# A change to a kernel

A Trainium2 kernel in raw Bass. Each change is traced through the code before it is run; then its result is given, and at the end why.

## The inputs

The reference program's inputs, by name, type and shape:

~~~text
x: float32 [12500, 16]
src: int32 [412500]
dst: int32 [412500]
edge_attr_8: float32 [412500, 8]
edge_weight1: float32 [412500, 1]
L0_gnn_edge_w: float32 [3, 8, 256]
L0_gnn_edge_b: float32 [3, 256]
L0_gnn_root_w: float32 [3, 16, 16]
L0_gnn_root_b: float32 [3, 16]
L0_gnn_bn_gamma: float32 [2, 16]
L0_gnn_bn_beta: float32 [2, 16]
L0_gnn_pred_w: float32 [16, 16]
L0_gnn_pred_b: float32 [16]
L1_gnn_W: float32 [16, 16]
L1_gnn_b: float32 [16]
~~~

## The kernel

This version passes the check below. Parts that the changes do not touch are left out, as marked.

~~~python
import numpy as np
import concourse.bass as bass
from concourse import mybir
from contextlib import ExitStack
F32, BF16, F16, I32 = mybir.dt.float32, mybir.dt.bfloat16, mybir.dt.float16, mybir.dt.int32
F32R = mybir.dt.float32r
ALU = mybir.AluOpType
ACT = mybir.ActivationFunctionType
AX = mybir.AxisListType
P = 128
N, D, EF, E, LAYERS = 12500, 16, 8, 412500, 3
FB = EF + 1
ROW = FB * D
ZONES = 4
NEAR = 25
NB = ZONES * NEAR
LANES = N // NB
DIGITS = P - LANES
NPAD = NB * P
T = 26
CHUNKS = 124
STREAM = T * CHUNKS
EPAD = P * STREAM
SLOTS = 2
GB = 5
GROUPS = NB // GB
CW = ROW + D
PER_BANK = 512 // CW
TP_CONV, TP_MAX = 11, 12
TP_KEYS = max(TP_CONV, TP_MAX)
TH = -(-TP_CONV // 2)
LOTS = ((0, TH), (TH, TP_CONV))
TRIO = 3
PIECES = [[(k, min(TRIO, b - a - k)) for k in range(0, b - a, TRIO)] for a, b in LOTS]
HALF = 64
DEEP = TRIO * D
LOT = HALF + DEEP
BANKS = 4
HEAD = 4
ROW_SLOTS = 5
W0, W1, W2 = 104, 64, 62
KEY_LOADS = 3
LOOK = 2 * GB
LOOKS = NB // LOOK
FOUND = GB * W2
PE_EDGES = TP_KEYS * P
FAR = 2.0 ** 90
BIG = 1.5e38
ROUND = 1.5 * 2.0 ** 23
LN_EPS = BN_EPS = 1e-5
# ... lines 51 to 55 left out
    def __init__(self, sem):
        self.sem, self.n = sem, 0
def build(nc, io):
    ctx = ExitStack()
    def sb(name, shape, dt=F32):
        return ctx.enter_context(nc.sbuf_tensor(name, shape, dt))
    def sem(name):
        return Count(ctx.enter_context(nc.semaphore(name)))
    def slots(make, name, *a):
        return [make(f"{name}{s}", *a) for s in range(SLOTS)]
    with ctx:
        conv_table = nc.dram_tensor("conv_table", (NPAD, ROW), F32, kind="Internal").ap()
        max_table = nc.dram_tensor("max_table", (NPAD, D), F32, kind="Internal").ap()
        scanned = nc.dram_tensor("scanned", (EPAD, D), F32, kind="Internal").ap()
        key_rows = nc.dram_tensor("key_rows", (1 + DIGITS, CHUNKS, PE_EDGES), F16, kind="Internal").ap()
# ... lines 71 to 73 left out
        scanned_rows = scanned.rearrange("(p t) c -> p (t c)", p=P)
        src = sb("src", [P, STREAM], I32)
        same = sb("same", [P, STREAM], BF16)
        same_first = sb("same_first", [P, CHUNKS])
        x = sb("x_res", [P, NB, D])
        h = sb("h", [P, NB, D])
        agg = sb("agg", [P, NB, D])
        root = sb("root", [P, NB, D])
        tmp = sb("tmp", [P, NB, D])
        ident = sb("ident", [P, P])
        ones = sb("ones", [P, P])
        lanes = sb("lanes", [P, P])
        conv_w = sb("conv_w", [GB * D + 1, GB * CW])
        lin_w = sb("lin_w", [GB * D + 1, 2, GB * D])
        gamma = sb("gamma", [P, LAYERS - 1, D])
        beta = sb("beta", [P, LAYERS - 1, D])
        ends_i = sb("ends_i", [P, NB], I32)
        rank = sb("rank", [P, 3, NB])
        rank_i = sb("rank_i", [P, NB], I32)
        node_id = sb("node_id", [P, NB])
        row_first = sb("row_first", [W0, 1])
        row_level = sb("row_level", [W0, LOOKS])
        digits = [sb(f"digits{k}", [W0, W1 + 1], BF16) for k in range(2)]
        edge_w = sb("edge_w", [LOT, TRIO * ROW])
        stat = sb("stat", [P, NB])
        stat2 = sb("stat2", [P, NB])
# ... lines 100 to 112 left out
        carry_hi = sb("carry_hi", [P, NB, D])
        idx = slots(sb, "idx", [P, T], I32)
        G = slots(sb, "gathered", [P, T, ROW])
        attr_pair = sb("attr_pair", [P, SLOTS * T * EF])
        attr = [attr_pair[:, s * T * EF:(s + 1) * T * EF].rearrange("p (t f) -> p t f", f=EF) for s in range(SLOTS)]
        attr1 = [attr_pair[:, s * T:(s + 1) * T] for s in range(SLOTS)]
        pe_attr = slots(sb, "pe_attr", [P, TP_CONV, FB])
        msg_flat = sb("msg", [P, 448])
        msg = msg_flat[:, 0:D * T].rearrange("p (d t) -> p d t", t=T)
        flags = slots(sb, "flags", [P, D, T], BF16)
        run_pair = sb("run_pair", [P, SLOTS, T, D])
        run = [run_pair[:, s, :, :] for s in range(SLOTS)]
        parts = [sb(f"part{k}", [P, ZONES * NEAR, D], F32R) for k in range(2)]
        zone_lane = sb("zone_lane", [P, ZONES])
        hot_line = sb("hot_line", [P, 2])
        key_pair = sb("key_pair", [P, SLOTS, PE_EDGES], F16)
        keys = [key_pair[:, s, :] for s in range(SLOTS)]
        apart = slots(sb, "apart", [P, PE_EDGES], F16)
        hot_key = slots(sb, "hot_key", [P, ZONES, PE_EDGES], F32R)
        xe = slots(sb, "xe", [P, 2 * LOT])
        xeT = sb("xeT", [LOT, P])
        dst = G[1][:, :, :].rearrange("p t c -> p (t c)")[:, 0:STREAM].bitcast(I32)
        pe_src, pe_tmp = (t[0:CHUNKS, :, :].rearrange("p b d -> p (b d)")[:, 0:PE_EDGES].bitcast(I32)
                          for t in (agg, tmp))
        hs = slots(sb, "hs", [P, GB * D + 1])
        hT = slots(sb, "hT", [GB * D + 1, P])
        rows = slots(sb, "rows", [P, GB, ROW])
        g_rows = G[1][:, 0:3 * GB, :]
        row_slots = rows + [g_rows[:, k * GB:(k + 1) * GB, :] for k in range(3)]
        g_words = [g[:, :, :].rearrange("p t c -> p (t c)").bitcast(I32) for g in G]
        run_words = run_pair[:, :, :, :].rearrange("p s t d -> p (s t d)").bitcast(I32)
        found_places = [g_words[0][:, k * FOUND:(k + 1) * FOUND] for k in range(12)]
        found_places += [run_words[:, k * FOUND:(k + 1) * FOUND] for k in range(2)]
        found_places += [msg_flat[:, 0:FOUND].bitcast(I32), g_words[1][:, STREAM:STREAM + FOUND]]
        TAIL = len(found_places)
        found_places += [g_words[1][:, STREAM - k * FOUND:STREAM - (k - 1) * FOUND] for k in range(1, 4)]
        found = [found_places[g % len(found_places)].rearrange("p (b w) -> p b w", w=W2) for g in range(GROUPS)]
        look_flat = key_pair[:, :, :].rearrange("p s e -> p (s e)").bitcast(I32)
# ... lines 151 to 154 left out
        pT = [ctx.enter_context(nc.psum_tensor(f"pT{s}", [P, 512], F32)) for s in range(SLOTS)]
        pY = [ctx.enter_context(nc.psum_tensor(f"pY{s}", [P, 3, 512], F32)) for s in range(SLOTS)]
        pE = pY[0]
        pA = pT[1]
        pG = [b[:, 0:NEAR * D] for b in (pY[0][:, 2, :], pY[1][:, 0, :], pY[1][:, 1, :], pY[1][:, 2, :])]
        s_first = sem("s_first")
        s_x = sem("s_x")
        s_dst = sem("s_dst")
        s_in = sem("s_in")
        s_w = sem("s_w")
        s_init = sem("s_init")
        s_free = slots(sem, "s_free")
        s_idx = slots(sem, "s_idx")
        s_run = slots(sem, "s_run")
        s_scan = slots(sem, "s_scan")
        s_flags = slots(sem, "s_flags")
        s_runfree = sem("s_runfree")
        s_step = sem("s_step")
# ... lines 173 to 180 left out
        s_tr = slots(sem, "s_tr")
        s_hT = slots(sem, "s_hT")
# ... lines 183 to 195 left out
        s_v = sem("s_v")
# ... lines 197 to 203 left out
        def on(engine):
            return programs[engine].append
        def gate(eng, who, s, value):
            eng.wait_ge(s.sem, value)
            if who == "pool":
                eng.sem_inc(tick[who].sem, 1)
        def bump(s, n=1):
            s.n += n
            return s.n
        first_loads = [(row_first, io["row_first"]), (rows_two, io["pieces"]), (counting, io["counting"]),
                       (node_id, io["node_id"])]
        node_loads = [(x, io["x"]), (ident, io["ident"]), (conv_w, io["conv_w"][0]), (root, io["digit_rows"])]
        dst_loads = [(dst, io["dst"])]
        loads = [(pe_src, io["pe_src"]), (src, io["src"]), (lanes, io["lanes"]),
                 (ones, io["real"]), (lin_w, io["lin_w"]), (gamma, io["gamma"]), (beta, io["beta"]),
                 (edge_i, io["borders"]), (zone_lane, io["zone_lane"]), (hot_line, io["hot_line"]),
                 (row_i, io["borders_row"]), (edge_w, io["edge_w"][0])]
        def sync_start(e):
            for lot, s in ((first_loads, s_first), (node_loads, s_x), (dst_loads, s_dst), (loads, s_in)):
                for tile, ap in lot:
                    e.dma_start(tile[tuple(slice(None) for _ in tile.shape)], ap).then_inc(s.sem, 16)
        on("sync")(sync_start)
        bump(s_in, 16 * len(loads))
        IN_ALL = s_in.n
        FIRST_ALL = bump(s_first, 16 * len(first_loads))
        NODE_ALL = bump(s_x, 16 * len(node_loads))
        DST_ALL = bump(s_dst, 16 * len(dst_loads))
        def step(e, ins):
            ins.then_inc(s_step.sem, 1)
            s_step.n += 1
            e.wait_ge(s_step.sem, s_step.n)
        def tt(e, out, a, b, op):
            return e.tensor_tensor(out, a, b, op)
        INIT_ALL = 2 + 4 * SLOTS
        def vector_start(e):
            for s in range(SLOTS):
                e.memset(hs[s][:, :], 1.0).then_inc(s_init.sem, 1)
                e.memset(scan[s][:, :, :], 0.0).then_inc(s_init.sem, 1)
                e.memset(pe_attr[s][:, :, :], 1.0).then_inc(s_init.sem, 1)
                e.memset(xe[s][:, :], 0.0).then_inc(s_init.sem, 1)
                e.sem_inc(s_free[s].sem, 1)
            e.memset(carry[:, D:D + 1], 1.0).then_inc(s_init.sem, 1)
            e.wait_ge(s_first.sem, FIRST_ALL)
            e.wait_ge(s_init.sem, INIT_ALL - 1)
        def vector_parts(e):
            e.wait_ge(s_x.sem, NODE_ALL)
            step(e, e.memset(parts[1][:, :, :].bitcast(F32), 0.0))
            step(e, e.tensor_copy(parts[0][:, :, :], root[:, :, :]))
        def whole_parts(e, out, of, by, middle):
            step(e, e.tensor_scalar(out, of, by, middle, ALU.mult, ALU.add))
            step(e, e.tensor_scalar(out, out, ROUND, None, ALU.add))
            step(e, e.tensor_scalar(out, out, ROUND, None, ALU.subtract))
        def vector_same(e):
            e.wait_ge(s_dst.sem, DST_ALL)
            step(e, e.memset(same[:, 0:1], 0.0))
            step(e, e.tensor_tensor(same[:, 1:STREAM], dst[:, 1:STREAM], dst[:, 0:STREAM - 1], ALU.is_equal))
            firsts = same[:, :].rearrange("p (c t) -> p c t", t=T)[:, :, 0]
            step(e, e.tensor_copy(same_first[:, :], firsts))
            e.memset(firsts, 0.0).then_inc(s_init.sem, 1)
        def vector_masks(e):
            e.wait_ge(s_in.sem, IN_ALL)
# ... lines 265 to 291 left out
        def masks_and_keys():
            on("vector")(vector_masks)
            v = s_v.n
            bump(s_v, 1 + DIGITS)
            def sync_keys(e):
                for k, (n, half) in enumerate(((0, apart[0]), (3, keys[1]), (1, apart[1]), (2, keys[0]))):
                    e.wait_ge(s_v.sem, v + k + 1)
                    e.dma_start(key_rows[n, :, :], half[0:CHUNKS, :]).then_inc(s_keys.sem, 16)
                e.wait_ge(s_keys.sem, 16 * (1 + DIGITS))
            on("sync")(sync_keys)
        def credits(name, engine, counts):
            def f(e):
                for c in counts:
                    e.sem_inc(c.sem, 1)
            on(engine)(f)
            for c in counts:
                c.n = 1
# ... lines 309 to 323 left out
        def spread(t):
            return t.unsqueeze(2).to_broadcast([P, NB, D])
# ... lines 326 to 330 left out
            def vec(e):
                step(e, e.tensor_reduce(stat[:, :], x[:, :, :], AX.X, ALU.add))
                step(e, e.tensor_scalar(stat[:, :], stat[:, :], 1.0 / D, None, ALU.mult))
                step(e, tt(e, h[:, :, :], x[:, :, :], spread(stat[:, :]), ALU.subtract))
                step(e, tt(e, tmp[:, :, :], h[:, :, :], h[:, :, :], ALU.mult))
                step(e, e.tensor_reduce(stat2[:, :], tmp[:, :, :], AX.X, ALU.add))
                e.tensor_scalar(stat2[:, :], stat2[:, :], 1.0 / D, LN_EPS, ALU.mult,
                                ALU.add).then_inc(s_v.sem, 1)
                e.wait_ge(s_a.sem, a0 + 1)
                step(e, e.reciprocal(stat2[:, :], stat[:, :]))
                step(e, tt(e, tmp[:, :, :], h[:, :, :], spread(stat2[:, :]), ALU.mult))
                step(e, e.tensor_scalar(h[:, :, :], tmp[:, :, :], 0.0, None, ALU.max))
            on("vector")(vec)
            def act(e):
                e.wait_ge(s_v.sem, v0)
                e.activation(stat[:, :], stat2[:, :], ACT.Sqrt).then_inc(s_a.sem, 1)
            on("scalar")(act)
            publish_h()
        def publish_h():
            bump(s_v)
            on("vector")(lambda e: e.memset(sink[:, :], 0.0).then_inc(s_v.sem, 1))
        def node_product(weights, width, evacuate, wait_weights=None):
            v_ready = s_v.n
            b = {k: [c.n for c in cs] for k, cs in
                 dict(hs=s_hs, tr=s_tr, hT=s_hT, mm=s_mm, rows=s_rows).items()}
            per_bank = 512 // width if width * GB > 512 else GB
            pieces = [(k, min(per_bank, GB - k)) for k in range(0, GB, per_bank)]
            it = GROUPS // SLOTS
            def act_stage(e, i, s):
                hf = h[:, :, :].rearrange("p b d -> p (b d)")
                e.copy(hs[s][:, 0:GB * D], hf[:, bass.ds((i * SLOTS + s) * GB * D, GB * D)]
                       ).then_inc(s_hs[s].sem, 1)
            def act_pair(e, i, more):
                for s in range(SLOTS):
                    gate(e, "act", s_tr[s], i + (b["tr"][s] + 1))
                    if more:
                        act_stage(e, i + 1, s)
                    gate(e, "act", s_mm[s], i + b["mm"][s])
                    e.copy(hT[s][:, :], pT[s][0:GB * D + 1, 0:P]).then_inc(s_hT[s].sem, 1)
            def act(e):
                e.wait_ge(s_v.sem, v_ready)
                for s in range(SLOTS):
                    e.wait_ge(s_tr[s].sem, b["tr"][s])
                    act_stage(e, 0, s)
                with e.Fori(0, it - 1) as i:
                    act_pair(e, i, True)
                act_pair(e, it - 1, False)
            on("scalar")(act)
            def pe_turn(e, i, s):
                gate(e, "pe", s_hs[s], i + (b["hs"][s] + 1))
                e.transpose(pT[s][0:GB * D + 1, 0:P], hs[s][:, :], ident[:, :]).then_inc(s_tr[s].sem, 1)
            def pe_pair(e, i, more):
                for s in range(SLOTS):
                    gate(e, "pe", s_hT[s], i + (b["hT"][s] + 1))
                    if more:
                        pe_turn(e, i + 1, s)
                    gate(e, "pe", s_rows[s], i + b["rows"][s])
                    for n, (k, m) in enumerate(pieces):
                        ins = e.matmul(pY[s][:, n, 0:m * width], hT[s][:, :],
                                       weights[:, k * width:(k + m) * width], start=True, stop=True)
                    ins.then_inc(s_mm[s].sem, 1)
            def pe(e):
                if wait_weights is not None:
                    e.wait_ge(wait_weights[0].sem, wait_weights[1])
                for s in range(SLOTS):
                    pe_turn(e, 0, s)
                with e.Fori(0, it - 1) as i:
                    pe_pair(e, i, True)
                pe_pair(e, it - 1, False)
            on("tensor")(pe)
            evacuate(pieces, it, b)
            for cs in (s_hs, s_tr, s_hT, s_mm, s_rows):
                for c in cs:
                    bump(c, it)
        def table_product(wait_weights):
            def evacuate(pieces, it, b):
                stored = [sem(f"s_store{len(programs['sync'])}_{r}") for r in range(ROW_SLOTS)]
                flat = root[:, :, :].rearrange("p b d -> p (b d)")
                def vec(e):
                    for g in range(GROUPS):
                        s, r = g % SLOTS, g % ROW_SLOTS
                        gate(e, "dve", s_mm[s], g // SLOTS + b["mm"][s] + 1)
                        if g >= ROW_SLOTS:
                            gate(e, "dve", stored[r], g // ROW_SLOTS * 16)
                        for n, (k, m) in enumerate(pieces):
                            ps = pY[s][:, n, 0:m * CW].rearrange("p (b c) -> p b c", c=CW)
                            e.tensor_copy(row_slots[r][:, k:k + m, :], ps[:, :, 0:ROW])
                            ins = e.tensor_copy(flat[:, g * (GB * D) + k * D:g * (GB * D) + (k + m) * D].rearrange(
                                "p (b d) -> p b d", d=D), ps[:, :, ROW:CW])
                        ins.then_inc(s_rows[s].sem, 1)
                on("vector")(vec)
                def sp(e):
                    for g in range(GROUPS):
                        s, r = g % SLOTS, g % ROW_SLOTS
                        gate(e, "sp", s_rows[s], g // SLOTS + b["rows"][s] + 1)
                        e.dma_start(conv_rows[:, g * GB:(g + 1) * GB, :], row_slots[r][:, :, :]
                                    ).then_inc(stored[r].sem, 16)
                    for r in range(ROW_SLOTS):
                        e.wait_ge(stored[r].sem, 16 * len(range(r, GROUPS, ROW_SLOTS)))
                    e.sem_inc(s_tab.sem, 1)
                on("sync")(sp)
                bump(s_tab)
            node_product(conv_w, CW, evacuate, wait_weights)
        def residual_product(weights):
            def evacuate(pieces, it, b):
                (k, m), = pieces
                flat = x[:, :, :].rearrange("p b d -> p (b d)")
                def vec(e):
                    with e.Fori(0, it) as i:
                        for s in range(SLOTS):
                            gate(e, "dve", s_mm[s], i + b["mm"][s] + 1)
                            there = flat[:, bass.ds((i * SLOTS + s) * GB * D, GB * D)]
                            e.tensor_tensor(there, there, pY[s][:, 0, 0:GB * D], ALU.add).then_inc(s_rows[s].sem, 1)
                on("vector")(vec)
            node_product(weights, D, evacuate)
        def pool_gather(name, table, width, steps, iters, ready):
            got = slots(sem, f"s_got_{name}")
            b_idx = [c.n for c in s_idx]
            def pool(e):
                for c, v in ready:
                    e.wait_ge(c.sem, v)
                with e.Fori(0, iters) as i:
                    for s in range(SLOTS):
                        gate(e, "pool", s_idx[s], i + (b_idx[s] + 1))
                        for t in range(steps):
                            e.indirect_dma_start(
                                out=G[s][:, t, 0:width], out_offset=None, in_=table[:, :],
                                in_offset=bass.IndirectOffsetOnAxis(ap=idx[s][:, t:t + 1], axis=0)
                            ).then_inc(got[s].sem, 16)
# ... lines 460 to 462 left out
            return got
        def node_gather(name, indices, table, width, ready, vec_group):
            b_free = [c.n for c in s_free]
            iters = GROUPS // SLOTS
            def act(e):
                e.wait_ge(s_ends.sem, 1)
                with e.Fori(0, iters) as i:
                    for s in range(SLOTS):
                        gate(e, "act", s_free[s], i + b_free[s])
                        e.copy(idx[s][:, 0:GB], indices[:, bass.ds((i * SLOTS + s) * GB, GB)]
                               ).then_inc(s_idx[s].sem, 1)
            on("scalar")(act)
            got = pool_gather(name, table, width, GB, iters, ready)
            def vec_pair(e, i, last):
                for s in range(SLOTS):
                    gate(e, "dve", got[s], (i + 1) * (16 * GB))
                    vec_group(e, i, s, last and s == SLOTS - 1)
            def vec(e):
                with e.Fori(0, iters - 1) as i:
                    vec_pair(e, i, False)
                vec_pair(e, iters - 1, True)
            on("vector")(vec)
        def load_keys(e, keyed, n):
            flat = key_pair[:, :, :].rearrange("p s e -> p (s e)")
            wide = P - 16
            for a, b in ((0, wide), (wide, LANES)):
                e.dma_start(flat[a:b, :], key_pairs[bass.ds(n, 1), :].to_broadcast([b - a, SLOTS * PE_EDGES])
                            ).then_inc(keyed.sem, 16)
            e.dma_start(flat[LANES:P, :], digit_pairs[:, bass.ds(n, 1), :].rearrange("k i c -> k (i c)")
                        ).then_inc(keyed.sem, 16)
        def hot_zones(e, n, s, zones, b_abs, tp):
            at = n * (2 * ZONES) + (b_abs + zones[0] * 2)
            cols = slice((TP_KEYS - tp) * P, PE_EDGES)
            gate(e, "act", s_abs, at)
            for k, z in enumerate(zones):
                e.activation(apart[k][:, cols], keys[s][:, cols], ACT.Abs, bias=zone_lane[:, z:z + 1]
                             ).then_inc(s_abs.sem, 1)
            gate(e, "act", s_abs, at + 2)
            for k, z in enumerate(zones):
                e.activation(hot_key[s][:, z, cols], apart[k][:, cols], ACT.Relu, bias=hot_line[:, 1:2],
                             scale=hot_line[:, 0:1]).then_inc(s_abs.sem, 1)
        def hots_begin(e, keyed, i, s, b_abs, tp):
            gate(e, "act", keyed, i * (16 * KEY_LOADS) + 16 * KEY_LOADS)
            hot_zones(e, i * SLOTS + s, s, (0, 1), b_abs, tp)
        def hots_end(e, i, s, b_abs, tp):
            hot_zones(e, i * SLOTS + s, s, (2, 3), b_abs, tp)
            gate(e, "act", s_abs, (i * SLOTS + s) * (2 * ZONES) + (b_abs + 2 * ZONES))
            e.sem_inc(s_hotk[s].sem, 1)
        def first_keys(name):
            keyed = sem(f"s_keyed_{name}")
            b_hotk = [c.n for c in s_hotk]
            def load(n):
                def sp(e):
                    if b_hotk[0] + n:
                        for s in range(SLOTS):
                            e.wait_ge(s_hotk[s].sem, b_hotk[s] + n)
                    load_keys(e, keyed, n)
                on("sync")(sp)
            load(0)
            return keyed, lambda: load(1)
        def first_hots(keyed, tp):
            b_gath, b_abs = s_gath.n, s_abs.n
            def act(e):
                if b_gath:
                    e.wait_ge(s_gath.sem, b_gath)
                for s in range(SLOTS):
                    hots_begin(e, keyed, 0, s, b_abs, tp)
                    hots_end(e, 0, s, b_abs, tp)
            on("scalar")(act)
        def edges(name, table, width, attr_dram, attr_width, ready, is_max, v_parts, keyed):
# ... lines 533 to 544 left out
            def after(c):
                i, s = c
                return (i, 1) if s == 0 else (i + 1, 0)
            def number(c):
                return c[0] * SLOTS + c[1]
            pair = SLOTS * T * attr_width
            def load_attr(e, i):
                e.dma_start(attr_pair[:, 0:pair], attr_dram[:, bass.ds(i * pair, pair)]).then_inc(loaded.sem, 16)
# ... lines 553 to 566 left out
            def sp(e):
                for s in range(SLOTS):
                    e.wait_ge(s_free[s].sem, b_free[s])
                load_attr(e, 0)
                with e.Fori(0, iters - 2) as i:
                    sp_body(e, i, True, True)
                sp_body(e, iters - 2, False, True)
                sp_body(e, iters - 1, False, False)
                e.sem_inc(s_tab.sem, 1)
            on("sync")(sp)
            bump(s_tab)
            def since_bank(j):
                if j >= BANKS:
                    return BANKS
                return tp + j - max(k for k in range(tp) if k % BANKS == j)
            def pe_step(e, c, j):
                i, s = c
                bank = j % BANKS
                at = (TP_KEYS - tp + j) * P
                gate(e, "pe", s_pick, number(c) * tp + (b_pick + j - since_bank(j) + 1))
                for z in range(ZONES):
                    for k, part in enumerate(parts):
                        ins = e.matmul(pG[bank], hot_key[s][:, z, at:at + P], part[:, z * NEAR:(z + 1) * NEAR, :],
                                       start=(z == 0 and k == 0), stop=(z == ZONES - 1 and k == 1))
                ins.then_inc(s_gath.sem, 1)
            def pe_turn(e, c, half):
                if is_max:
                    return
                a, b = LOTS[half]
                gate(e, "pe", s_pick, number(c) * tp + (b + b_pick))
                e.transpose(pT[0][0:LOT, 0:P], xe[c[1]][:, half * LOT:(half + 1) * LOT], ident[:, :]
                            ).then_inc(s_xt.sem, 1)
            def pe_product(e, c, half):
                if is_max:
                    return
                gate(e, "pe", s_xeT, number(c) * 2 + (half + 1 + b_xeT))
                gate(e, "pe", s_multiplied, number(c) * 2 + (half + b_mul))
                for q, (k, m) in enumerate(PIECES[half]):
                    rows_of = slice(q * HALF, q * HALF + DEEP)
                    e.matmul(pE[:, q, 0:m * ROW], xeT[rows_of, :], edge_w[rows_of, 0:m * ROW],
                             start=True, stop=True).then_inc(s_prod.sem, 1)
            def pe_hots(e, c):
                gate(e, "pe", s_hotk[c[1]], c[0] + (b_hotk[c[1]] + 1))
# ... lines 610 to 627 left out
            def pe(e):
                e.wait_ge(s_v.sem, v_parts)
                for s in range(SLOTS):
                    e.wait_ge(s_rows[s].sem, rows_taken[s])
                pe_hots(e, first)
                for j in range(HEAD):
                    pe_step(e, first, j)
                pe_body(e, first, (0, 1))
                with e.Fori(0, iters - 1) as i:
                    pe_body(e, (i, 1), (i + 1, 0))
                    pe_body(e, (i + 1, 0), (i + 1, 1))
                pe_body(e, last, None)
            on("tensor")(pe)
            def act_turn(e, c, half):
                if is_max:
                    return
                gate(e, "act", s_xt, number(c) * 2 + (half + 1 + b_xt))
                gate(e, "act", s_prod, number(c) * 4 + (2 * half + b_prod))
                e.copy(xeT[:, :], pT[0][0:LOT, 0:P]).then_inc(s_xeT.sem, 1)
            def act_factors(e, c):
                i, s = c
                gate(e, "act", loaded, i * 16 + 16)
                if is_max:
                    gate(e, "act", s_multiplied, number(c) + b_mul)
                    e.copy(pA[:, 0:T], attr1[s]).then_inc(s_factors.sem, 1)
                else:
                    gate(e, "act", s_multiplied, number(c) * 2 + (b_mul - 1))
                    e.copy(pe_attr[s][:, :, 0:EF], attr[s][:, tg:T, :]).then_inc(s_pe_factors.sem, 1)
                    gate(e, "act", s_multiplied, number(c) * 2 + b_mul)
                    e.copy(pA[:, 0:tg * EF], attr[s][:, 0:tg, :].rearrange("p t f -> p (t f)")
                           ).then_inc(s_factors.sem, 1)
            def act_flags(e, c):
                i, s = c
                gate(e, "act", s_scan[s], i + b_scan[s])
                e.copy(flags[s][:, :, :], same[:, bass.ds(number(c) * T, T)].unsqueeze(1).to_broadcast([P, D, T])
                       ).then_inc(s_flags[s].sem, 1)
            def act_store(e, c):
                i, s = c
                gate(e, "act", s_scan[s], i + (b_scan[s] + 1))
                gate(e, "act", s_runfree, i + b_rf)
                e.copy(run[s][:, :, :], scan[s][:, :, :].rearrange("p d t -> p t d")).then_inc(s_run[s].sem, 1)
            def act_body(e, c, c1, c3):
                act_turn(e, c1, 0)
                act_factors(e, c1)
                act_flags(e, c1)
                if c is not None:
                    act_store(e, c)
                if c3 is not None:
                    gate(e, "act", s_gath, number(c1) * tp + (tp + b_gath))
                    hots_begin(e, keyed, *c3, b_abs, tp)
                act_turn(e, c1, 1)
                if c3 is not None:
                    hots_end(e, *c3, b_abs, tp)
            def act(e):
                e.wait_ge(s_init.sem, INIT_ALL + is_max)
                act_body(e, None, (0, 0), (1, 0))
                act_body(e, (0, 0), (0, 1), (1, 1))
                with e.Fori(1, iters - 1) as i:
                    act_body(e, (i - 1, 1), (i, 0), (i + 1, 0))
                    act_body(e, (i, 0), (i, 1), (i + 1, 1))
                act_body(e, (iters - 2, 1), (iters - 1, 0), None)
                act_body(e, (iters - 1, 0), last, None)
                act_store(e, last)
            on("scalar")(act)
            def pick(e, c, j):
                i, s = c
                gate(e, "dve", s_gath, number(c) * tp + (b_gath + j + 1))
                at = j * D
                if not is_max:
                    half, k = divmod(j, TH)
                    at = half * LOT + k // TRIO * HALF + k % TRIO * D
                e.tensor_reduce(xe[s][:, at:at + D], pG[j % BANKS].rearrange("p (r d) -> p d r", d=D),
                                AX.X, ALU.max).then_inc(s_pick.sem, 1)
            MARKS = 3 if is_max else 4
            base = [0]
            def lot_product(e, c, half):
                i, s = c
                if half == 0:
                    gate(e, "dve", s_pe_factors, number(c) + (b_pefac + 1))
                gate(e, "dve", s_prod, number(c) * 4 + (2 * half + 2 + b_prod))
                g4 = G[s][:, :, :].rearrange("p t (d f) -> p t d f", f=FB)
                for q, (k, m) in enumerate(PIECES[half]):
                    at = LOTS[half][0] + k
                    ins = tt(e, g4[:, tg + at:tg + at + m, :, :],
                             pE[:, q, 0:m * ROW].rearrange("p (t d f) -> p t d f", d=D, f=FB),
                             pe_attr[s][:, at:at + m, :].unsqueeze(2).to_broadcast([P, m, D, FB]), ALU.mult)
                ins.then_inc(s_multiplied.sem, 1)
            def body(e, c, c1, c2, got):
# ... lines 716 to 719 left out
                def mark(ins):
                    ins.then_inc(s_step.sem, 1)
                    marks[0] += 1
                    return marks[0]
                def need(k):
                    gate(e, "dve", s_step, n * MARKS + (base[0] + k))
                def next_picks(*js):
                    for j in js:
                        if c1 is not None and j < tp:
                            pick(e, c1, j)
                def head_picks(*js):
                    for j in js:
                        if c2 is not None:
                            pick(e, c2, j)
                def pool_columns_read():
                    if c2 is not None:
                        indices(e, (i + 1, s))
                def first_row():
                    by, join = (ALU.add, ALU.max) if is_max else (ALU.mult, ALU.add)
                    return mark(e.scalar_tensor_tensor(msg[:, :, 0], scan[1 - s][:, :, T - 1],
                                                       same_first[:, bass.ds(n, 1)], msg[:, :, 0], by, join))
                def flat(t):
                    return t[:, :, :].rearrange("p d t -> p (d t)")
                def rows_of(a, b):
                    return msg[:, :, a:b].rearrange("p d t -> p t d")
# ... lines 745 to 762 left out
                    def total(a, b):
                        return mark(e.tensor_reduce(
                            rows_of(a, b), g[:, a:b, :].rearrange("p t (d f) -> p t d f", f=FB), AX.X, ALU.add))
# ... lines 766 to 785 left out
                e.tensor_tensor_scan(flat(scan[s]), flat(flags[s]), flat(msg), 0.0,
                                     ALU.add if is_max else ALU.mult,
                                     ALU.max if is_max else ALU.add).then_inc(s_scan[s].sem, 1)
                next_picks(7, 8)
                if not is_max and c1 is not None:
# ... lines 791 to 796 left out
            def indices(e, c):
                i, s = c
                return e.tensor_scalar(idx[s][:, 0:tg], src[:, bass.ds(number(c) * T, tg)],
                                       0.0, None, ALU.add).then_inc(s_idx[s].sem, 1)
# ... lines 801 to 831 left out
        def parts_of_h():
            v = bump(s_v)
            def vec(e):
                step(e, e.tensor_copy(parts[0][0:LANES, :, :], h[0:LANES, :, :]))
                step(e, tt(e, tmp[0:LANES, :, :], h[0:LANES, :, :], parts[0][0:LANES, :, :].bitcast(F32), ALU.subtract))
                e.tensor_copy(parts[1][0:LANES, :, :], tmp[0:LANES, :, :]).then_inc(s_v.sem, 1)
            on("vector")(vec)
            return v
        def hand_over_vec():
            v = bump(s_v)
            on("vector")(lambda e: e.memset(sink[:, :], 0.0).then_inc(s_v.sem, 1))
            return v
        def last_of(e, level, width, cols):
            r = rank[:, level, cols]
            step(e, e.tensor_scalar(r, r, -1.0, 0.0, ALU.add, ALU.max))
            if level:
                step(e, e.scalar_tensor_tensor(r, rank[:, level - 1, cols], float(width), r, ALU.mult, ALU.add))
        def compare(e, entries, nodes_of, out):
            shape = [P, GB, entries.shape[2]]
            hit = carry_hi[:, :, :].rearrange("p b d -> p (b d)")[:, 0:GB * shape[2]].rearrange(
                "p (b w) -> p b w", b=GB)
            step(e, tt(e, hit, entries, nodes_of.unsqueeze(2).to_broadcast(shape), ALU.is_le))
            step(e, e.tensor_reduce(out, hit, AX.X, ALU.add))
        look_banks = [pY[s][:, k, 0:GB * (W1 + 1)].rearrange("p (b w) -> p b w", w=W1 + 1)
                      for s in range(SLOTS) for k in range(2)]
        def look_digits(e):
            step(e, e.tensor_scalar(rows_high, rows_two, 7, 7, ALU.logical_shift_right, ALU.logical_shift_left))
            step(e, e.tensor_scalar(rows_low, rows_two, P - 1, None, ALU.bitwise_and))
            for part, half in zip(digits, (rows_high, rows_low)):
                tt(e, part[:, 0:W1], half[:, 0:W1], half[:, W1:2 * W1], ALU.subtract)
            e.memset(digits[0][:, W1:W1 + 1], 0.0)
            step(e, e.memset(digits[1][:, W1:W1 + 1], 1.0))
            for g in range(LOOKS):
                ins = e.tensor_scalar(row_level[:, g:g + 1], row_first[:, 0:1], -float(g * LOOK), None, ALU.add)
            step(e, ins)
        def look_ahead(e, g):
            if g >= 2:
                e.wait_ge(s_look.sem, g - 1)
            e.tensor_scalar(ahead[g % 2], counting, row_level[:, g:g + 1], None, ALU.is_ge).then_inc(s_ahead.sem, 1)
        def look_product(e, g):
            e.wait_ge(s_ahead.sem, g + 1)
            if g >= 2:
                e.wait_ge(s_ranked.sem, g - 1)
            for b in range(LOOK):
                bank, at = look_banks[g % 2 * 2 + b // GB], b % GB
                for k, part in enumerate(digits):
                    ins = e.matmul(bank[:, at, :], ahead[g % 2][:, b * P:(b + 1) * P], part[:, :],
                                   start=(k == 0), stop=(k == 1))
            ins.then_inc(s_look.sem, 1)
        def look_rank(e, g):
            e.wait_ge(s_look.sem, g + 1)
            for k in range(2):
                bank, cols = look_banks[g % 2 * 2 + k], slice(g * LOOK + k * GB, g * LOOK + (k + 1) * GB)
                compare(e, bank[:, :, 0:W1], node_id[:, cols], rank[:, 1, cols])
                step(e, e.tensor_copy(rank[:, 0, cols], bank[:, :, W1]))
            cols = slice(g * LOOK, (g + 1) * LOOK)
            last_of(e, 0, None, cols)
            last_of(e, 1, W1, cols)
            e.tensor_copy(rank_i[:, cols], rank[:, 1, cols]).then_inc(s_ranked.sem, 1)
        def look_group(*groups):
            def vec(e):
                for g in groups:
                    if g == 0:
                        look_ahead(e, 0)
                    if g + 1 < LOOKS:
                        look_ahead(e, g + 1)
                    look_rank(e, g)
            on("vector")(vec)
            def pe(e):
                for g in groups:
                    look_product(e, g)
            on("tensor")(pe)
# ... lines 904 to 918 left out
        def look_ends(groups):
            def vec(e):
                for g in groups:
                    cols = slice(g * GB, (g + 1) * GB)
                    e.wait_ge(s_found[g].sem, 16 * GB)
                    compare(e, found[g], node_id[:, cols], rank[:, 2, cols])
                    e.sem_inc(s_compared.sem, 1)
                if groups[-1] == GROUPS - 1:
                    last_of(e, 2, W2, slice(0, NB))
                    e.tensor_copy(ends_i[:, :], rank[:, 2, :]).then_inc(s_ends.sem, 1)
            on("vector")(vec)
        def nodes(name, is_max, normed=False):
# ... lines 931 to 958 left out
            def pe(e):
                e.wait_ge(s_v.sem, v0 + 1)
                e.transpose(pT[0][0:D, 0:P], state[:, :], ident[:, :]).then_inc(s_p.sem, 1)
                e.wait_ge(s_v.sem, v0 + 2)
                e.transpose(pT[1][:, 0:D], carry_row[:, :], ident[0:D, 0:D]).then_inc(s_p.sem, 1)
                e.wait_ge(s_v.sem, v0 + 3)
                for s in range(SLOTS):
# ... lines 966 to 995 left out
            def group_of(t, i, s):
                flat = t[:, :, :].rearrange("p b d -> p (b d)")
                return flat[:, bass.ds((i * SLOTS + s) * GB * D, GB * D)].rearrange("p (b d) -> p b d", d=D)
            def chunk(e, i, s, last):
                tt(e, group_of(whole, i, s), G[s][:, 0:GB, 0:D], group_of(joined, i, s), by
                   ).then_inc(s_free[s].sem, 1)
                if normed:
                    gate(e, "dve", s_free[s], i + (taken[s] + 1))
                    e.tensor_reduce(sums[:, bass.ds((i * SLOTS + s) * D, D)],
                                    group_of(agg, i, s).rearrange("p b d -> p d b"), AX.X, ALU.add
                                    ).then_inc(s_sums.sem, 1)
# ... lines 1007 to 1010 left out
            def vec_all(e):
                for s in range(SLOTS):
                    e.wait_ge(s_free[s].sem, done[s])
                if normed:
                    e.wait_ge(s_sums.sem, b_sums + GROUPS)
            on("vector")(vec_all)
        def batch_norm(layer):
            p0, v0, a0 = s_p.n, s_v.n, s_a.n
            bump(s_p, 2)
# ... lines 1020 to 1022 left out
            def over_blocks(t):
                return t.unsqueeze(1).to_broadcast([P, NB, D])
            def vec(e):
# ... lines 1026 to 1033 left out
                e.wait_ge(s_p.sem, p0 + 2)
                e.tensor_scalar(bn[:, 1, :], pT[0][:, 0:D], 1.0 / N, BN_EPS, ALU.mult, ALU.add
                                ).then_inc(s_v.sem, 1)
                e.wait_ge(s_a.sem, a0 + 1)
                step(e, e.reciprocal(bn[:, 3, :], bn[:, 2, :]))
                step(e, tt(e, bn[:, 3, :], bn[:, 3, :], gamma[:, layer, :], ALU.mult))
                step(e, tt(e, tmp[:, :, :], agg[:, :, :], over_blocks(bn[:, 3, :]), ALU.mult))
                step(e, tt(e, tmp[:, :, :], tmp[:, :, :], over_blocks(beta[:, layer, :]), ALU.add))
                step(e, e.tensor_scalar(h[:, :, :], tmp[:, :, :], 0.0, None, ALU.max))
            on("vector")(vec)
            def pe(e):
                for k in range(2):
                    e.wait_ge(s_v.sem, v0 + 1 + k)
                    e.matmul(pT[0][:, 0:D], ones[:, :], bn[:, 0, :], start=True, stop=True
                             ).then_inc(s_p.sem, 1)
            on("tensor")(pe)
            def act(e):
                e.wait_ge(s_v.sem, v0 + 3)
                e.activation(bn[:, 2, :], bn[:, 1, :], ACT.Sqrt).then_inc(s_a.sem, 1)
            on("scalar")(act)
            publish_h()
        on("vector")(look_digits)
        look_gathers()
        look_group(0, 1)
        on("vector")(vector_parts)
        norm_relu()
        for layer in range(LAYERS):
            if layer == 0:
                look_group(2)
            v_parts = parts_of_h()
            if layer == 0:
                on("vector")(vector_same)
                on("vector")(lambda e: e.sem_inc(s_cleared.sem, 1))
                look_group(*range(3, LOOKS))
                masks_and_keys()
                look_ends(range(0, 8))
                keyed, second_keys = first_keys("conv0")
            table_product((s_w, s_w.n) if layer else (s_x, NODE_ALL))
            if layer == 0:
                look_ends(range(8, GROUPS))
                second_keys()
                first_hots(keyed, TP_CONV)
            edges(f"conv{layer}", conv_table, ROW, io["attr"], EF, [(s_tab, s_tab.n)], False,
                  v_parts, keyed)
            if layer < LAYERS - 1:
                def load_w(e, prod=s_prod.n, nxt=layer + 1):
                    e.wait_ge(s_prod.sem, prod)
                    e.dma_start(conv_w[:, :], io["conv_w"][nxt]).then_inc(s_w.sem, 16)
                    e.dma_start(edge_w[:, :], io["edge_w"][nxt]).then_inc(s_w.sem, 16)
                on("sync")(load_w)
                bump(s_w, 32)
            keyed, second_keys = first_keys(f"after{layer}")
            second_keys()
            nodes(f"end{layer}", False, layer < LAYERS - 1)
            first_hots(keyed, TP_CONV if layer < LAYERS - 1 else TP_MAX)
            if layer < LAYERS - 1:
                batch_norm(layer)
            else:
                def last_relu(e):
                    step(e, e.tensor_scalar(h[:, :, :], agg[:, :, :], 0.0, None, ALU.max))
                on("vector")(last_relu)
                publish_h()
        residual_product(lin_w[:, 0, :])
        all_rows = [c.n for c in s_rows]
        def order_x(e):
            for s in range(SLOTS):
                e.wait_ge(s_rows[s].sem, all_rows[s])
        on("vector")(order_x)
        norm_relu()
        h_ready = s_v.n
        v_parts = parts_of_h()
        max_stored = sem("s_max_table")
        def store_h(e):
            e.wait_ge(s_v.sem, h_ready)
            e.dma_start(max_table.rearrange("(p b) c -> p b c", p=P), h[:, :, :]).then_inc(max_stored.sem, 16)
        on("sync")(store_h)
        def to_max(e):
            e.tensor_scalar(same_first[:, :], same_first[:, :], BIG, -BIG, ALU.mult, ALU.add)
            step(e, e.tensor_scalar(same[:, :], same[:, :], BIG, -BIG, ALU.mult, ALU.add))
            e.sem_inc(s_init.sem, 1)
# ... lines 1114 to 1116 left out
        publish_h()
        residual_product(lin_w[:, 1, :])
        done = [c.n for c in s_rows]
        def write_out(e):
            for s in range(SLOTS):
                e.wait_ge(s_rows[s].sem, done[s])
            e.dma_start(io["out"], x[:, :, :]).then_inc(s_out.sem, 16)
            e.wait_ge(s_out.sem, 16)
        on("sync")(write_out)
        block = ctx.enter_context(nc.Block())
        def attach(decorate, name):
            @decorate
            def _(e):
                for f in programs[name]:
                    f(e)
        attach(block.sync, "sync")
        attach(block.gpsimd, "gpsimd")
        attach(block.scalar, "scalar")
        attach(block.vector, "vector")
        attach(block.tensor, "tensor")
def kernel(**inputs):
    import concourse.bacc as _bacc
    from concourse.bass_utils import run_bass_kernel_spmd as _run
    def streams(a, fill):
        a = np.asarray(a).reshape(E, -1)
        out = np.full((EPAD, a.shape[1]), fill, a.dtype)
        out[:E] = a
        return out.reshape(P, -1)
    def diagonal(n, blocks, width, bias):
        out = np.zeros((n * D + 1, n * width), np.float32)
        for b in range(n):
            out[b * D:(b + 1) * D, b * width:(b + 1) * width] = blocks
            out[n * D, b * width:(b + 1) * width] = bias
        return out
    f = {k: np.asarray(v) for k, v in inputs.items()}
    dst = streams(f["dst"], NPAD - 1)
    first, last = dst[:, 0], dst[:, -1]
    none = np.full(1, -1, dst.dtype)
    prev_last, prev_first = np.concatenate([none, last[:-1]]), np.concatenate([none, first[:-1]])
    next_first = np.concatenate([first[1:], none])
    x = np.zeros((NPAD, D), np.float32)
    x[:N] = f["x"]
    conv_w, edge_w = [], []
    for layer in range(LAYERS):
        ew = f["L0_gnn_edge_w"][layer].reshape(EF, D, D).transpose(1, 2, 0)
        eb = f["L0_gnn_edge_b"][layer].reshape(D, D, 1)
        rows = np.concatenate([ew, eb], axis=2).reshape(D, ROW)
        block = np.concatenate([rows, f["L0_gnn_root_w"][layer]], axis=1)
        bias = np.concatenate([np.zeros(ROW, np.float32), f["L0_gnn_root_b"][layer]])
        conv_w.append(diagonal(GB, block, CW, bias))
        trio = diagonal(TRIO, block[:, :ROW], ROW, bias[:ROW])[:-1]
        edge_w.append(np.concatenate([trio, np.zeros((HALF - DEEP, TRIO * ROW), np.float32), trio]))
    lin_w = np.stack([diagonal(GB, f["L0_gnn_pred_w"], D, f["L0_gnn_pred_b"]),
                      diagonal(GB, f["L1_gnn_W"].T, D, f["L1_gnn_b"])], axis=1)
    order = np.arange(P)
    real = order < LANES
    near = np.arange(NEAR)
    digit_rows = np.zeros((P, ZONES, NEAR, D), np.float32)
    for k, digit in enumerate((near % ZONES, near // ZONES % ZONES, near // ZONES ** 2)):
        digit_rows[LANES + k] = -(digit == np.arange(ZONES)[:, None])[:, :, None].astype(np.float32)
    digit_rows = digit_rows.reshape(P, NB, D)
    pieces = dst.reshape(-1)[::W2].reshape(W0, W1)
    arrays = {
        "src": streams(f["src"], 0), "dst": dst, "attr": streams(f["edge_attr_8"], 0),
        "weight": streams(f["edge_weight1"], 0),
        "x": x.reshape(P, NB, D),
        "ident": np.eye(P, dtype=np.float32),
        "node_id": np.arange(NPAD, dtype=np.float32).reshape(P, NB),
        "row_first": np.concatenate([np.zeros(1, dst.dtype), dst.reshape(-1)[W1 * W2::W1 * W2]]
                                    ).astype(np.float32)[:, None],
        "pieces": np.concatenate([pieces, np.concatenate([np.zeros((1, W1), pieces.dtype), pieces[:-1]])], axis=1),
        "counting": np.broadcast_to((NB * order + np.arange(LOOK)[:, None]).reshape(-1).astype(np.float32),
                                    (W0, LOOK * P)),
        "edge_w": np.stack(edge_w),
        "zone_lane": -(np.where(real, ZONES * order, 0)[:, None] + np.arange(ZONES)).astype(np.float32),
        "hot_line": np.where(real[:, None], [[-1.0, 1.0]], [[FAR, 0.0]]).astype(np.float32),
        "digit_rows": digit_rows,
        "pe_src": streams(f["src"], 0).reshape(P, CHUNKS, T)[:, :, T - TP_KEYS:].transpose(1, 2, 0).reshape(
            CHUNKS, PE_EDGES),
        "lanes": np.broadcast_to(order.astype(np.float32), (P, P)),
        "real": np.broadcast_to(real.astype(np.float32)[:, None], (P, P)),
        "lin_w": lin_w, "conv_w": np.stack(conv_w),
        "gamma": np.broadcast_to(f["L0_gnn_bn_gamma"], (P, LAYERS - 1, D)),
        "beta": np.broadcast_to(f["L0_gnn_bn_beta"], (P, LAYERS - 1, D)),
# ... lines 1201 to 1205 left out
    io = {k[3:]: nc.dram_tensor(k, v.shape, mybir.dt.from_np(v.dtype), kind="ExternalInput").ap()
          for k, v in arrays.items()}
    io["out"] = nc.dram_tensor("out", (P, NB, D), F32, kind="ExternalOutput").ap()
# ... lines 1209 to 1212 left out
~~~

## The check

Each version is built for the chip and then run in the instruction-level simulator with its race detector on. The run must end, and the outputs must be finite and agree with the reference within bounds. A version can fail by a data race, a semaphore race, a deadlock, NaN or inf, wrong values, a read of memory that it has not written, or a refusal by the build. The simulator fills memory that was never written with NaN and refuses most reads of bytes that still belong to an earlier tile. The race detector takes semaphore waits and drains, with what follows from them, as order. Queue order serves between TensorE's matmuls and transposes, except in the row-tile case below; on another engine it does not order a compute instruction's write after an earlier compute instruction's read, whatever the distance. It also counts as data races, when nothing orders them, two engines on one PSUM bank and 32-partition quadrant, reads included; two matmuls from different row tiles of one tiling mode into one bank and quadrant; and two Pool instructions in which different Q7 cores both read or both write the same 16 partitions, the cores being counted from each operand's start partition. A wait on an engine's compute instruction covers its earlier compute instructions. Most reads of SBUF or PSUM bytes last written under another tensor's name are refused, padding included.

## Change 1, to the kernel above

~~~diff
--- before.py
+++ after.py
@@ -83,8 +83,8 @@
         ident = sb("ident", [P, P])
         ones = sb("ones", [P, P])
         lanes = sb("lanes", [P, P])
-        conv_w = sb("conv_w", [GB * D + 1, GB * CW])
-        lin_w = sb("lin_w", [GB * D + 1, 2, GB * D])
+        conv_w = sb("conv_w", [P, GB * CW])
+        lin_w = sb("lin_w", [P, 2, GB * D])
         gamma = sb("gamma", [P, LAYERS - 1, D])
         beta = sb("beta", [P, LAYERS - 1, D])
         ends_i = sb("ends_i", [P, NB], I32)
@@ -134,8 +134,8 @@
         dst = G[1][:, :, :].rearrange("p t c -> p (t c)")[:, 0:STREAM].bitcast(I32)
         pe_src, pe_tmp = (t[0:CHUNKS, :, :].rearrange("p b d -> p (b d)")[:, 0:PE_EDGES].bitcast(I32)
                           for t in (agg, tmp))
-        hs = slots(sb, "hs", [P, GB * D + 1])
-        hT = slots(sb, "hT", [GB * D + 1, P])
+        hs = slots(sb, "hs", [P, P])
+        hT = slots(sb, "hT", [P, P])
         rows = slots(sb, "rows", [P, GB, ROW])
         g_rows = G[1][:, 0:3 * GB, :]
         row_slots = rows + [g_rows[:, k * GB:(k + 1) * GB, :] for k in range(3)]
@@ -234,10 +234,11 @@
             e.wait_ge(s_step.sem, s_step.n)
         def tt(e, out, a, b, op):
             return e.tensor_tensor(out, a, b, op)
-        INIT_ALL = 2 + 4 * SLOTS
+        INIT_ALL = 2 + 5 * SLOTS
         def vector_start(e):
             for s in range(SLOTS):
-                e.memset(hs[s][:, :], 1.0).then_inc(s_init.sem, 1)
+                e.memset(hs[s][:, 0:GB * D + 1], 1.0).then_inc(s_init.sem, 1)
+                e.memset(hs[s][:, GB * D + 1:P], 0.0).then_inc(s_init.sem, 1)
                 e.memset(scan[s][:, :, :], 0.0).then_inc(s_init.sem, 1)
                 e.memset(pe_attr[s][:, :, :], 1.0).then_inc(s_init.sem, 1)
                 e.memset(xe[s][:, :], 0.0).then_inc(s_init.sem, 1)
@@ -349,8 +350,8 @@
         def publish_h():
             bump(s_v)
             on("vector")(lambda e: e.memset(sink[:, :], 0.0).then_inc(s_v.sem, 1))
-        def node_product(weights, width, evacuate, wait_weights=None):
-            v_ready = s_v.n
+        def node_product(weights, width, evacuate, wait_weights=None, h_ready=None):
+            v_ready = s_v.n if h_ready is None else h_ready
             b = {k: [c.n for c in cs] for k, cs in
                  dict(hs=s_hs, tr=s_tr, hT=s_hT, mm=s_mm, rows=s_rows).items()}
             per_bank = 512 // width if width * GB > 512 else GB
@@ -366,7 +367,7 @@
                     if more:
                         act_stage(e, i + 1, s)
                     gate(e, "act", s_mm[s], i + b["mm"][s])
-                    e.copy(hT[s][:, :], pT[s][0:GB * D + 1, 0:P]).then_inc(s_hT[s].sem, 1)
+                    e.copy(hT[s][:, :], pT[s][:, 0:P]).then_inc(s_hT[s].sem, 1)
             def act(e):
                 e.wait_ge(s_v.sem, v_ready)
                 for s in range(SLOTS):
@@ -378,7 +379,7 @@
             on("scalar")(act)
             def pe_turn(e, i, s):
                 gate(e, "pe", s_hs[s], i + (b["hs"][s] + 1))
-                e.transpose(pT[s][0:GB * D + 1, 0:P], hs[s][:, :], ident[:, :]).then_inc(s_tr[s].sem, 1)
+                e.transpose(pT[s][:, 0:P], hs[s][:, :], ident[:, :]).then_inc(s_tr[s].sem, 1)
             def pe_pair(e, i, more):
                 for s in range(SLOTS):
                     gate(e, "pe", s_hT[s], i + (b["hT"][s] + 1))
@@ -402,7 +403,7 @@
             for cs in (s_hs, s_tr, s_hT, s_mm, s_rows):
                 for c in cs:
                     bump(c, it)
-        def table_product(wait_weights):
+        def table_product(wait_weights, h_ready):
             def evacuate(pieces, it, b):
                 stored = [sem(f"s_store{len(programs['sync'])}_{r}") for r in range(ROW_SLOTS)]
                 flat = root[:, :, :].rearrange("p b d -> p (b d)")
@@ -430,7 +431,7 @@
                     e.sem_inc(s_tab.sem, 1)
                 on("sync")(sp)
                 bump(s_tab)
-            node_product(conv_w, CW, evacuate, wait_weights)
+            node_product(conv_w, CW, evacuate, wait_weights, h_ready)
         def residual_product(weights):
             def evacuate(pieces, it, b):
                 (k, m), = pieces
@@ -1060,6 +1061,7 @@
         for layer in range(LAYERS):
             if layer == 0:
                 look_group(2)
+            h_ready = s_v.n if layer else None
             v_parts = parts_of_h()
             if layer == 0:
                 on("vector")(vector_same)
@@ -1068,7 +1070,7 @@
                 masks_and_keys()
                 look_ends(range(0, 8))
                 keyed, second_keys = first_keys("conv0")
-            table_product((s_w, s_w.n) if layer else (s_x, NODE_ALL))
+            table_product((s_w, s_w.n) if layer else (s_x, NODE_ALL), h_ready)
             if layer == 0:
                 look_ends(range(8, GROUPS))
                 second_keys()
@@ -1142,8 +1144,8 @@
         out = np.full((EPAD, a.shape[1]), fill, a.dtype)
         out[:E] = a
         return out.reshape(P, -1)
-    def diagonal(n, blocks, width, bias):
-        out = np.zeros((n * D + 1, n * width), np.float32)
+    def diagonal(n, blocks, width, bias, deep=P):
+        out = np.zeros((deep, n * width), np.float32)
         for b in range(n):
             out[b * D:(b + 1) * D, b * width:(b + 1) * width] = blocks
             out[n * D, b * width:(b + 1) * width] = bias
@@ -1164,7 +1166,7 @@
         block = np.concatenate([rows, f["L0_gnn_root_w"][layer]], axis=1)
         bias = np.concatenate([np.zeros(ROW, np.float32), f["L0_gnn_root_b"][layer]])
         conv_w.append(diagonal(GB, block, CW, bias))
-        trio = diagonal(TRIO, block[:, :ROW], ROW, bias[:ROW])[:-1]
+        trio = diagonal(TRIO, block[:, :ROW], ROW, bias[:ROW], DEEP + 1)[:-1]
         edge_w.append(np.concatenate([trio, np.zeros((HALF - DEEP, TRIO * ROW), np.float32), trio]))
     lin_w = np.stack([diagonal(GB, f["L0_gnn_pred_w"], D, f["L0_gnn_pred_b"]),
                       diagonal(GB, f["L1_gnn_W"].T, D, f["L1_gnn_b"])], axis=1)
~~~

### Trace

1. The diff, hunk by hunk.
   - `conv_w` and `lin_w` go from 81 to 128 partitions; the free sizes stay 800 and 2x80.
   - `hs` becomes [128,128] (was [128,81]) and `hT` becomes [128,128] (was [81,128]).
   - `INIT_ALL` goes from `2 + 4 * SLOTS` to `2 + 5 * SLOTS`. The `hs` memset splits into columns 0:81 = 1.0 and 81:128 = 0.0, both on `s_init`.
   - `node_product` takes `h_ready`, used as the ACT wait value on `s_v`.
   - The copy to `hT` reads `pT[s][:, 0:P]`, and the transpose writes `pT[s][:, 0:P]`.
   - `table_product` passes `h_ready` on; the layer loop takes it before `parts_of_h()`, for layers 1 and 2 only.
   - On the host, `diagonal` gets `deep=P`, with `DEEP + 1` for `edge_w`.

2. Host shapes. `CW` = 144 + 16 = 160, so each `conv_w` array is (128, 800) and the stack is (3, 128, 800). The tile is [128, 800]; both `io["conv_w"][0]` and `io["conv_w"][nxt]` match. `lin_w` stacked on axis 1 gives (128, 2, 80), as its tile. For `edge_w`, deep = 49, the bias goes to row 48 and `[:-1]` leaves 48 rows; 48 + 16 + 48 = 112 = `LOT`. All shapes agree.

3. `s_init` count. Per slot there are two `hs` memsets, `scan`, `pe_attr` and `xe`: five. Two slots give 10, and `carry` makes 11. `INIT_ALL` = 12, so `e.wait_ge(s_init.sem, INIT_ALL - 1)` needs 11. `vector_same` brings the twelfth and `to_max` the thirteenth, which is `INIT_ALL + is_max`. No printed wait holds a stale number.

4. Are all bytes of the widened operands written? `act_stage` writes `hs[s][:, 0:80]`; column 80 keeps 1.0 and columns 81:128 keep 0.0. The memsets precede VectorE's wait for 11, VectorE later raises `s_v`, ACT waits for that, and PE waits on `s_hs`. ACT's overwrite and PE's read of 81:128 are thereby both ordered. The transpose fills all 128 partitions of `pT[s][:, 0:128]`, and the copy fills all of `hT[s]`. `conv_w` and `lin_w` are loaded whole before `s_x`, `s_w` or `s_in` waits.

5. Values. Rows 81 to 127 of `hT` are 0, and so are those rows of both weights, so K = 128 adds only zero times zero. Row 80 is still 1 against the bias row. The output is 128 by m*width: pieces of 3 and 2 blocks give 480 and 320 columns, within one 512-word bank. The result is unchanged.

6. Does the transpose now collide in PSUM partitions 96 to 127? Previously 81 partitions covered quadrants 0 to 2. Inside the loop, turn i+1 on slot s follows `gate(e, "pe", s_hT[s], i + b + 1)`, after ACT's read of turn i. At trip 0, PE needs `s_hs` = b + 1, which ACT raises only after the `s_v` wait. At it = 10, the last turn is 9, issued in trip 8 after `s_hT` = b + 9. Then `act_pair(e, 9, False)` reads it after `s_tr` = b + 10. Earlier users of those partitions, such as `pA` on `pT[1]`, LOT-high transposes in `pT[0]` and the batch-norm read of `pT[0][:, 0:D]`, come before `publish_h` in VectorE's order or are consumed before it. The widened access follows the same waits and leaves no unordered pair in the printed lines.

7. What does the earlier `s_v` value let go? Take layer 1 and call the count after `publish_h` V. `h_ready` = V and `v_parts` = V + 1. ACT formerly waited for V + 1 and now for V. The V increment is the `sink` memset, after `step(... h[:, :, :] ...)` in `batch_norm`, so `h` is complete. `parts_of_h` only reads `h`, alongside ACT's read of SBUF; two readers are no race.

8. Could other increments meet the wait at V? The printed raises of `s_v` are VectorE instructions, in that engine's order, and V + 1 comes only after two `step` waits behind V. In layer 0, `h_ready` is None and `s_v.n` is read inside `node_product` as before, after `masks_and_keys`.

9. Who relied on V + 1 through ACT? VectorE's last `tensor_copy` in `parts_of_h` reads `tmp` and writes `parts[1]`. The next VectorE instructions are the evacuation, which writes `rows`, `G[1]` and `root` and touches neither. Later writes of `tmp` in `batch_norm` need that read finished. The `edges` PE program still opens with `e.wait_ge(s_v.sem, v_parts)`, and each `pick` waits on `s_gath` raised by PE after it. Order returns there, and PE's reads of `parts` are guarded by the same wait.

10. Do PE's early matmuls into `pY` race with VectorE? During `parts_of_h` VectorE touches only SBUF. The earlier picks from `pG` and products from `pE` precede V, and PE reaches `pY` only through ACT after V. Evacuation's writes to `G[1]` and `root` follow `s_mm`, which implies V, and so the earlier `nodes` accesses on VectorE. Parts of `nodes` and `batch_norm` are left out, but `publish_h` stands behind all of them.

11. Are the weights in place when PE starts earlier? PE waits `(s_w, s_w.n)`: 32 for layer 1 and 64 for layer 2, all DMAs counted. The reload waits for `s_prod` at the end of the edges, after the previous table product in PE order.

12. Could it deadlock? One wait got weaker and none was added, and each slot's turn counts are the same, so no cycle can arise.

13. Space. `hs` grows by 2 * 47 * 4 = 376 bytes per partition; `hT`, `conv_w` and `lin_w` do not grow along the free dimension, and row count costs nothing extra. The printed tensors come to about 192,500 bytes before the change. The Trainium skill's SBUF page gives about 208 KiB usable (212,992 bytes). The hidden allocations (`carry` and others) prevent an exact total, but growth is small.

14. Operand legality. Start partitions are 0, dtypes are F32, the ACT copy goes from PSUM to SBUF, and the transpose is 128 by 128 with `ident` [128,128]. Nothing is refused here.

15. Weighing. No fault was found. The riskiest new access is ACT and PE running beside `parts_of_h`; `e.wait_ge(s_v.sem, v_parts)` in the `edges` PE program closes it, and `publish_h` closes the read of `h`. What doubt is left concerns hidden allocations or aliases. A pass is expected.

Verdict before the run: it passes the check (chance of passing: 90 in 100).

### Result

The version passed the check. It also gave the right result on a Trainium2 chip.

## Why change 1 passed

A near version failed with a data race:

~~~text
PsumBankConflict: PSUM bank conflict (core 0): PE WRITE(pY0) and the earlier DVE READ(pY0) both use PSUM bank 2, partitions 0-31, and nothing orders them: the earlier instruction is DVE instruction #139 and engine PE is only synchronized with DVE instructions through #136.
Prior Instruction I-3180 : DVE TensorCopy wait:S[s_step]>=93 out=[dt.float32@rank_set+80:[[300, 128], [1, 5]]] in=[dt.float32@pY0_set+64:[[1536, 128], [65, 5]]]  update:S[s_step]++1
[cut]
~~~

From that version to this one:

~~~diff
--- before.py
+++ after.py
@@ -1062,5 +1062,5 @@
             if layer == 0:
                 look_group(2)
-            h_ready = s_v.n
+            h_ready = s_v.n if layer else None
             v_parts = parts_of_h()
             if layer == 0:
~~~

The risky place is layer 0. `look_rank` reads `look_banks`, which are banks of `pY`, and the first table product writes the same `pY`. PE's last look product, g = 9, waits for `s_ahead` at 10, raised by `look_ahead(e, 9)` just before rank 8, and for `s_ranked` at 8; together these cover ranks 0 to 7 only. Rank 8 still reads `pY[0]`, and the product's first-trip gate on `s_rows` holds nothing back.

What orders them is ACT's `e.wait_ge(s_v.sem, v_ready)`. With `h_ready` None, `v_ready` is `s_v.n` read after `masks_and_keys()`. VectorE's raises to that value follow `look_group(*range(3, LOOKS))`, and PE's transposes and matmuls need ACT's copies.

The near version took `h_ready` before `parts_of_h()` in layer 0 too, so ACT could pass before ranks 2 to 9, since `publish_h` in `norm_relu` comes before `look_group(2)`. Its message names a DVE TensorCopy from `pY0_set+64` to `rank_set+80`: `bank[:, :, W1]` of g = 8, k = 0, into `rank[:, 0, 80:85]`. PE was synchronized only through #136, the read is #139. The cut message does not identify the PE write; likely it is the first matmul of table group 0.

The deciding rule is in the message and the PSUM page alike: two engines on one bank and quadrant need order. In layers 1 and 2 no look ranks remain, and the early value already follows `publish_h`. The wide transpose stays behind `s_hT` in each slot.

The trace in hindsight. The forecast was right. Step 8 decided it: it saw that layer 0 keeps the count read inside `node_product` after `masks_and_keys`. It did not say what that late count protects, and step 10 treated the `pY` banks only through `pG` and `pE`, leaving out `look_rank`. The recounts hold: 11 increments against `INIT_ALL - 1`, 376 bytes more for `hs`, printed tensors 192,504 bytes before the change. Steps 6, 10 and 13 leaned on left-out lines of `nodes`, `batch_norm` or allocations; the pass settles the fit in space and finds no race there in the simulator. The chip run gave the right result.

To carry over. When a wait is moved to an earlier count so that a product can start sooner, check each call separately for what the later count also ordered, above all other readers of the product's PSUM banks, such as the look ranks in layer 0.
